# A change to a kernel

A Trainium2 kernel in raw Bass. Each change is traced through the code before it is run; then its result is given, and at the end why.

## The inputs

From the reference program:

~~~python
kernel_name = 'mk_vit_tower_d4_tok_img1024_r4_1d1927'
~~~

The reference program's inputs, by name, type and shape:

~~~text
x: float32 [16, 3, 96, 96]
L0_tok_cls_token: float32 [1, 1, 256]
L0_tok_cls_pos_embedding: float32 [1, 1, 256]
L0_tok_ln1_g: float32 [768]
L0_tok_ln1_b: float32 [768]
L0_tok_W: float32 [768, 256]
L0_tok_bias: float32 [256]
L0_tok_ln2_g: float32 [256]
L0_tok_ln2_b: float32 [256]
L0_attn_Wq: float32 [256, 256]
L0_attn_bq: float32 [256]
L0_attn_Wk: float32 [256, 256]
L0_attn_bk: float32 [256]
L0_attn_Wv: float32 [256, 256]
L0_attn_bv: float32 [256]
L0_attn_Wo: float32 [256, 256]
L0_attn_bo: float32 [256]
L0_attn_Weq: float32 [256, 256]
L0_attn_beq: float32 [256]
L0_attn_Wek: float32 [256, 256]
L0_attn_bek: float32 [256]
L0_attn_amp_w: float32 [16, 256]
L0_attn_amp_b: float32 [16]
L0_attn_ph_w: float32 [16, 256]
L0_attn_ph_b: float32 [16]
L0_attn_mix_w: float32 [16, 16, 16]
L0_attn_mix_b: float32 [16, 16]
L0_attn_ln_g: float32 [256]
L0_attn_ln_b: float32 [256]
L0_ffn_router_weight: float32 [16, 256]
L0_ffn_router_bias: float32 [16]
L0_ffn_gate_up_proj: float32 [16, 256, 512]
L0_ffn_gate_up_bias: float32 [16, 512]
L0_ffn_down_proj: float32 [16, 256, 256]
L0_ffn_down_bias: float32 [16, 256]
L1_attn_wq: float32 [2, 256, 128]
L1_attn_wk: float32 [2, 256, 128]
L1_attn_wv: float32 [2, 256, 128]
L1_attn_wo: float32 [2, 128, 256]
L1_ffn_Wr: float32 [256, 8]
L1_ffn_W1: float32 [8, 256, 352]
L1_ffn_W2: float32 [8, 256, 352]
L1_ffn_W3: float32 [8, 352, 256]
L2_attn_Wq: float32 [256, 256]
L2_attn_bq: float32 [256]
L2_attn_Wk: float32 [256, 256]
L2_attn_bk: float32 [256]
L2_attn_Wv: float32 [256, 256]
L2_attn_bv: float32 [256]
L2_attn_Wo: float32 [256, 256]
L2_attn_bo: float32 [256]
L2_ffn_w_ln1: float32 [256]
L2_ffn_w_ln2: float32 [256]
L2_ffn_W_kvd: float32 [256, 64]
L2_ffn_W_qd: float32 [256, 64]
L2_ffn_W_ku: float32 [64, 128]
L2_ffn_W_qu: float32 [64, 128]
L2_ffn_W_vu: float32 [64, 256]
L2_ffn_W_ropeq: float32 [64, 128]
L2_ffn_W_ropek: float32 [256, 128]
L2_ffn_W_o: float32 [256, 256]
L2_ffn_Wg_s: float32 [256, 256]
L2_ffn_Wu_s: float32 [256, 256]
L2_ffn_Wd_s: float32 [256, 256]
L2_ffn_Wg_r: float32 [7, 256, 256]
L2_ffn_Wu_r: float32 [7, 256, 256]
L2_ffn_Wd_r: float32 [7, 256, 256]
L2_ffn_W_router: float32 [256, 7]
L2_ffn_routing_bias: float32 [7]
L3_attn_in_proj_weight: float32 [768, 256]
L3_attn_in_proj_bias: float32 [768]
L3_attn_out_proj_weight: float32 [256, 256]
L3_attn_out_proj_bias: float32 [256]
L3_ffn_router_w: float32 [8, 256]
L3_ffn_w1: float32 [8, 256, 1024]
L3_ffn_w2: float32 [8, 1024, 256]
~~~

## The kernel

This version passes the check below. Parts that the changes do not touch are left out, as marked.

~~~python
from contextlib import ExitStack
import numpy as np
import concourse.bass as bass
from concourse import mybir
F32 = mybir.dt.float32
F32R = mybir.dt.float32r
U32 = mybir.dt.uint32
ALU = mybir.AluOpType
ACT = mybir.ActivationFunctionType
AX = mybir.AxisListType
P = 128
IMAGES, SEQ, D = 16, 37, 256
# ... lines 13 to 15 left out
TILES = -(-TOKENS // P)
# ... lines 17 to 25 left out
REP = 3
# ... lines 27 to 36 left out
def offsets(parts):
    at, out = 0, {}
    for name, width in parts:
        out[name] = (at, width)
        at += width
    return out, at
# ... lines 43 to 53 left out
WEIGHT_AT, FIRST_COLS = offsets(WEIGHTS["tok"] + WEIGHTS["l0"])
# ... lines 55 to 57 left out
for layer in ("l1", "l3"):
    WEIGHT_AT.update({n: (FIRST_COLS + at, width) for n, (at, width) in offsets(WEIGHTS[layer])[0].items()})
WEIGHT_ROOM = FIRST_COLS + max(offsets(WEIGHTS[layer])[1] for layer in ("l1", "l3"))
COL_AT, COL_COLS = offsets([
    ("ln1_g", PK), ("ln1_b", PK), ("l0_bq", 2), ("l0_bk", 2), ("l0_beq", 2), ("l0_bek", 2), ("l0_bv", 2),
    ("l2_bq", 2), ("l2_bk", 2), ("w_ln1", 2), ("w_ln2", 2), ("l3_bq", 2), ("l3_bk", 2)])
ROW_AT, ROW_COLS = offsets([
# ... lines 65 to 67 left out
CONST_AT, CONST_COLS = offsets([
    ("ident", P), ("half", 2), ("minus_half", 2), ("ones", P), ("before", P), ("headmask", HPT), ("headmask4", 4), ("vmask37", HEADS), ("vmask16", HEADS),
# ... lines 70 to 76 left out
def constants():
# ... lines 78 to 80 left out
    c["ident"] = np.eye(P, dtype=f)
# ... lines 82 to 145 left out
def ordered(eng, sem, start=0):
    count = [0]
    def signal(ins):
        ins.then_inc(sem, 1)
        count[0] += 1
    def wait():
        eng.wait_ge(sem, start + count[0])
# ... lines 153 to 155 left out
    return link, signal, wait, count
def spread(ap, pattern, shape, **sizes):
    return ap.rearrange(pattern, **sizes).broadcast_to(shape)
def pipeline(eng, total, late, step, first=None):
    def has(m):
        return not isinstance(m, int) or 0 <= m < total
# ... lines 162 to 169 left out
def build(nc, a, out):
    with ExitStack() as ctx:
# ... lines 172 to 186 left out
        ps = ctx.enter_context(nc.psum_tensor("ps", [P, 8, 512], F32))
        w_sb = sb("w_sb", [P, WEIGHT_ROOM])
        col_sb = sb("col_sb", [P, COL_COLS])
        row_sb = sb("row_sb", [P, ROW_COLS])
        const_sb = sb("const_sb", [P, CONST_COLS])
        h = sb("h", [P, TILES, D])
        xn = sb("xn", [P, TILES, D])
        x_fm = sb("x_fm", [P, KT, PADDED])
        v_dram = nc.dram_tensor("v_scratch", [PADDED, D], F32).ap()
        x_dram = nc.dram_tensor("x_scratch", [PADDED, D], F32).ap()
        def weight(name, k=KT):
            at, width = WEIGHT_AT[name]
            return w_sb[:, at:at + width].rearrange("p (k n) -> p k n", k=k)
        def col(name, i=0, n=1):
            at = COL_AT[name][0] + i
            return col_sb[:, at:at + n]
        def row(name, n=None):
            at, width = ROW_AT[name]
            return row_sb[:, at:at + (n or width)]
        def const(name):
            at, width = CONST_AT[name]
            return const_sb[:, at:at + width]
        ident = const("ident")
        loaded = {n: sem(f"loaded_{n}") for n in [*WEIGHTS, "cols", "tok_rows", "rows", "ident", "consts"]}
        norm = {n: sem(f"norm_{n}") for n in ("chain", "var", "rstd", "normed", "turned", "copied_a", "copied_v")}
# ... lines 212 to 217 stand in the diff
            t0, t1 = tiles
            n = src.shape[2] // parts
            for t in range(t0, t1):
                for q in range(parts):
                    signal(dve.bn_stats(stats[:, t, q, :], src[:, t, q * n:(q + 1) * n]))
            wait()
            for t in range(t0, t1):
                signal(dve.bn_aggr(mv[:, t, :], stats[:, t, 0:parts, :]))
            wait()
            ve = ve[:, t0:t1]
            if rms:
                link(dve.tensor_tensor(ve, mv[:, t0:t1, 0], mv[:, t0:t1, 0], ALU.mult))
                dve.tensor_tensor(ve, ve, mv[:, t0:t1, 1], ALU.add).then_inc(s_var, 1)
            else:
                dve.tensor_scalar(ve, mv[:, t0:t1, 1], EPS, None, ALU.add).then_inc(s_var, 1)
        def group_power(pool, bufs, tiles, root, s_rstd):
            _, _, ve, r = bufs
            t0, t1 = tiles
            power = const("half" if root else "minus_half")[:, 0:t1 - t0]
            pool.tensor_tensor(r[:, t0:t1], ve[:, t0:t1], power, ALU.pow).then_inc(s_rstd, 1)
        def norm_parts(src, dst, rms=False, scale=None):
            n = done["norms"]
            done["norms"] += 1
# ... lines 241 to 243 left out
            def vector(dve, ready=lambda dve, g: None):
                link, signal, wait, count = ordered(dve, norm["chain"], done["chain"])
# ... lines 246 to 264 left out
                done["chain"] += count[0]
# ... lines 266 to 276 left out
            def tensor(pe):
                for t in range(TILES):
                    pe.wait_ge(norm["normed"], TILES * n + t + 1)
                    for k in range(KT):
                        o = ps[:, 2 * k + t // 4, (t % 4) * P:(t % 4 + 1) * P]
                        mm = pe.transpose(o, dst[:, t, k * P:(k + 1) * P], ident)
                    if t >= 3:
                        mm.then_inc(norm["turned"], 1)
            def scalar(act):
                for part, (c0, c1) in enumerate(((0, 512), (512, PADDED))):
                    act.wait_ge(norm["turned"], 2 * n + part + 1)
                    act.activation(x_fm[:, 0, c0:c1], ps[:, part, 0:c1 - c0], ACT.Copy,
                                   scale=1.0 if scale is None else col(scale, 0)).then_inc(norm["copied_a"], 1)
            return vector, gpsimd, tensor, scalar
        def normalise(src, dst, rms=False, scale=None):
            vector, gpsimd, tensor, scalar = norm_parts(src, dst, rms, scale)
            with nc.Block() as block:
                @block.vector
                def _(dve):
                    vector(dve)
                @block.gpsimd
                def _(pool):
                    gpsimd(pool)
                @block.tensor
                def _(pe):
                    tensor(pe)
# ... lines 303 to 311 stand in the diff
            width = sum(WEIGHT_FROM[parts[-1][0]]) - at
            sp.dma_start(w_sb[:, to:to + width], a["weights"][:, at:at + width]).then_inc(loaded[layer], 16)
        l0_width, l3_width = 3 * KT * D, 4096
        expert_w = sb("expert_w", [P, 2, 4096])
        s_w = [sem("expert_w0"), sem("expert_w1")]
        fetched = [0, 0]
        def fetch(sp, name, width, e, u):
            sp.dma_start(expert_w[:, u, 0:width], a[name][bass.ds(e, 1), :, :].rearrange("e p n -> p (e n)"))\
                .then_inc(s_w[u], 16)
        def tokens():
            with ExitStack() as st:
                pat = sb("pat", [P, TILES, PATCH_DIM], where=st)
                pat_n = sb("pat_n", [P, TILES, PATCH_DIM], where=st)
                pat_fm = sb("pat_fm", [P, PK, PADDED], where=st)
                fixed = sb("tok_fixed", [P, TILES, D], where=st)
                s_pat = [sem(f"tok_pat{t}") for t in range(TILES)]
                s_chain, s_var, s_rstd, s_normed, s_turned, s_fm, s_fm_v, s_mm, s_fix, s_var2, s_rstd2, s_gain = (
                    sem(f"tok_{n}") for n in ("chain", "var", "rstd", "normed", "turned", "fm", "fm_v", "mm", "fix",
                                              "var2", "rstd2", "gain"))
                vector, gpsimd, tensor, scalar = norm_parts(h, xn)
                ACT_K = 4
                with nc.Block() as block:
                    @block.sync
# ... lines 335 to 343 left out
                    def _(act):
                        act.dma_start(const_sb[:, 0:FIRST_CONST], a["consts"][:, 0:FIRST_CONST])\
                            .then_inc(loaded["ident"], 16)
# ... lines 347 to 362 left out
                    def _(pool):
# ... lines 364 to 366 left out
                        pool.wait_ge(loaded["ident"], 16)
# ... lines 368 to 381 left out
                    def _(pe):
                        def turn(t):
                            if t == 0:
                                pe.wait_ge(loaded["ident"], 16)
# ... lines 386 to 389 left out
                            for k in range(PK):
                                o = ps[:, 2 * (t % 2) + k // ACT_K, (k % ACT_K) * P:(k % ACT_K + 1) * P]
                                mm = pe.transpose(o, pat_n[:, t, k * P:(k + 1) * P], ident)
# ... lines 393 to 409 left out
                    def _(dve):
                        link, signal, wait, count = ordered(dve, s_chain)
# ... lines 412 to 490 left out
        def placed_values(tag, where):
# ... lines 492 to 498 left out
            def place(sp, heads):
                src = v_dram[0:TOKENS, :].rearrange("(b j) (h d) -> j b h d", j=SEQ, h=HEADS)
                sp.wait_ge(s_clear, 2)
                for hd in heads:
                    at = hd % REP * SEQ
                    for j0, j1 in ((0, WIDE), (WIDE, SEQ)):
                        sp.dma_start(v_bd[at + j0:at + j1, :, hd, 0:HD], src[j0:j1, :, hd, :]).then_inc(s_placed, 16)
            return v_bd, s_clear, s_placed, clear, place
        def attend(tag, placed, later, ctx_fm, q_fm, k_fm, eq_fm=None, ek_fm=None, mask=None, mask_op=None, scale=1.0):
            pairs = IMAGES // 2
# ... lines 509 to 515 left out
            with ExitStack() as st:
# ... lines 517 to 524 left out
                s_kbd, s_scores, s_read, s_soft, s_shift, s_probs, s_pt, s_pfm, s_av, s_ctx, s_ct, s_ctfm, s_norm, \
# ... lines 526 to 529 left out
                def bank(n, m):
                    return 2 * m if second else 2 * (n % 2)
                with nc.Block() as block:
# ... lines 533 to 536 left out
                    def _(pool):
                        pool.memset(probs[:, :, HEADS * SEQ:], 0.0).then_inc(s_pad, 1)
                        for n in range(pairs):
# ... lines 540 to 552 left out
                    def _(act):
                        act.preload_act_table(ACT.Exp)
                        for n in range(pairs + 3):
                            if 0 <= n - 1 < pairs:
# ... lines 557 to 573 left out
                            if n < pairs:
                                act.wait_ge(s_shift, n + 1)
                                if n >= 2:
                                    act.wait_ge(s_pt, n - 1)
                                act.activation(probs[:, n % 2, 0:HEADS * SEQ],
                                               shifted[:, n % 2, :, :].rearrange("p h j -> p (h j)"),
                                               ACT.Exp, scale=scale).then_inc(s_probs, 1)
                    @block.tensor
                    def _(pe):
                        pe.wait_ge(s_pad, 1)
                        for n in range(pairs + 3):
                            if n < pairs:
                                pe.wait_ge(s_kbd, (n + 1) * 2 * NMM)
                                if n >= SETS:
                                    pe.wait_ge(s_read, n - SETS + 1)
                                for m, fm in enumerate((q_fm, eq_fm)[:NMM]):
                                    for k in range(KT):
                                        for s in range(2):
                                            for r in range(2):
                                                c = (2 * n + s) * SEQ
                                                mm = pe.matmul(
                                                    ps[64 * s:64 * s + 64, bank(n, m) + r,
                                                       k * QUAD * SEQ:(k + 1) * QUAD * SEQ],
                                                    fm[64 * r:64 * r + 64, k, c:c + 64],
                                                    k_bd[64 * r:64 * r + 64, n % 2, s, m, k, :, :]
                                                    .rearrange("p h j -> p (h j)"), start=True, stop=True)
# ... lines 600 to 605 stand in the diff
                                for b in range(BLOCKS):
                                    mm = pe.transpose(ps[0:K3, 4 + b // 4, (b % 4) * P:(b % 4 + 1) * P],
                                                      probs[:, e % 2, b * K3:(b + 1) * K3], ident)
# ... lines 609 to 614 stand in the diff
                                for k in range(KT):
                                    mm = pe.transpose(ps[:, 7, k * P:k * P + PAIR],
                                                      ctx_tm[0:PAIR, e % 2, k * HPT:(k + 1) * HPT, :]
                                                      .rearrange("p h d -> p (h d)"), ident[0:PAIR, 0:PAIR])
                                mm.then_inc(s_ct, 1)
                            if 0 <= n - 2 < pairs:
                                e = n - 2
                                pe.wait_ge(s_pfm, 2 * e + 2)
                                if e == 0:
                                    pe.wait_ge(s_placed, 2 * 16 * HEADS)
                                if e >= 1:
                                    pe.wait_ge(s_ctx, e)
                                for b in range(BLOCKS):
                                    nh = min(REP, HEADS - REP * b)
                                    for s in range(2):
                                        rows = 64 if s == 0 else SEQ
                                        mm = pe.matmul(
                                            ps[64 * s:64 * s + rows, 6,
                                               b * REP * (HD + 1):(b * REP + nh) * (HD + 1)],
                                            p_fm[0:K3, e % 2, b, 64 * s:64 * s + rows],
# ... lines 635 to 640 stand in the diff
                        out3 = ps[0:PAIR, 6, 0:HEADS * (HD + 1)].rearrange("p (h d) -> p h d", h=HEADS)
                        def scores(n, m):
                            return ps[:, bank(n, m):bank(n, m) + 2, 0:HPT * SEQ].rearrange("p r (h j) -> p r h j", h=HPT)
                        link, _, _, _ = ordered(dve, s_soft)
                        for n in range(pairs + 2):
                            if n < pairs:
                                u = n % 2
                                raw = shifted[:, u, :, :].rearrange("p (r h) j -> p r h j", r=2)
                                dve.wait_ge(s_scores, n + 1)
                                if n >= 2:
                                    dve.wait_ge(s_probs, n - 1)
                                if second:
                                    e4 = e_sc[:, :, :].rearrange("p (r h) j -> p r h j", r=2)
                                    link(dve.tensor_tensor(e4, scores(n, 1), mask4, ALU.mult))
                                    dve.tensor_tensor(raw, scores(n, 0), e4, ALU.add).then_inc(s_read, 1)
                                else:
                                    dve.tensor_tensor(raw, scores(n, 0), mask4, mask_op).then_inc(s_read, 1)
                                dve.wait_ge(s_read, n + 1)
                                link(dve.tensor_reduce(top[:, u, :], shifted[:, u, :, :], AX.X, ALU.max))
                                dve.tensor_tensor(shifted[:, u, :, :], shifted[:, u, :, :],
                                                  spread(top[:, u, :], "p (h o) -> p h o", [P, HEADS, SEQ], o=1),
                                                  ALU.subtract).then_inc(s_shift, 1)
                            if 0 <= n - 2:
# ... lines 664 to 672 left out
        def project(tag, layer, jobs, v_terms, v_bias=None, v_tm=None, pads=(), between=None, prepare=None, then=None, split=None,
                    layers=()):
            rot = jobs[0][1] is not None
            swap = jobs[0][1] == "swap"
            both = rot and not swap
# ... lines 678 to 683 left out
            with ExitStack() as st:
# ... lines 685 to 688 left out
                swapped = sb(f"{tag}_swapped", [P, 2, HALF], where=st) if swap else None
                s_swap = sem(f"{tag}_swap", st)
                s_unit, s_v, s_vout, s_vd, s_pads, s_t, s_sum = (
                    sem(f"{tag}_{n}", st) for n in ("unit", "v", "vout", "vd", "pads", "t", "sum"))
                s_free = [sem(f"{tag}_free{i}", st) for i in range(slots)]
                with nc.Block() as block:
                    @block.tensor
                    def _(pe):
                        pe.wait_ge(loaded[layer], 16)
                        for t in range(TILES):
                            if t >= 4:
                                pe.wait_ge(s_vout, t - 3)
                            for k, (w, src) in enumerate(v_terms):
                                mm = pe.matmul(ps[:, 4 + t % 4, 0:D], src[:, t * P:(t + 1) * P], w,
                                               start=(k == 0), stop=(k == len(v_terms) - 1))
                            mm.then_inc(s_v, 1)
                        for i, ((terms, rterms, _, _, _, _), half) in enumerate(units):
                            slot = i % slots
                            if i >= slots:
                                pe.wait_ge(s_free[slot], i // slots)
                            c0 = half * HALF
                            for b, part in enumerate((terms, rterms) if both else (terms,)):
                                for k, (w, src) in enumerate(part):
                                    mm = pe.matmul(ps[:, slot * (2 if both else 1) + b, 0:HALF], w,
                                                   src[:, c0:c0 + HALF], start=(k == 0), stop=(k == len(part) - 1))
                            mm.then_inc(s_unit, 1)
                            if between is not None and i == 3:
# ... lines 716 to 721 stand in the diff
                        for t in range(TILES):
                            dve.wait_ge(s_v, t + 1)
                            src = ps[:, 4 + t % 4, 0:D]
                            if v_bias is None:
                                dve.tensor_copy(v_tm[:, t, :], src).then_inc(s_vout, 1)
                            else:
                                dve.tensor_tensor(v_tm[:, t, :], src, v_bias, ALU.add).then_inc(s_vout, 1)
                        def turned(i, b):
                            (_, _, _, _, cos, sin), _ = units[i]
                            slot = i % slots
                            src = ps[:, slot * 2 + b, 0:HALF] if both else ps[:, slot, 0:HALF]
                            if swap and b:
                                dve.wait_ge(s_swap, 2 * (i + 1))
                                src = swapped[:, i % 2, :]
                            dve.tensor_tensor(
                                (t1, t2)[b][:, i % RING, :].rearrange("p (i j) -> p i j", j=SEQ),
                                src.rearrange("p (i j) -> p i j", j=SEQ),
                                spread((cos, sin)[b], "p (a j) -> p a j", [P, HALF // SEQ, SEQ], a=1), ALU.mult)\
                                .then_inc(s_free[slot] if b else s_t, 1)
                        for i, ((_, _, dst, bias, _, _), half) in enumerate(units):
                            slot, c0 = i % slots, half * HALF
                            if rot:
                                dve.wait_ge(s_unit, i + 1)
# ... lines 745 to 751 left out
                                if swap and i == len(units) - 1:
# ... lines 753 to 762 left out
                    def _(act):
                        if split is not None:
                            split[-2](act)
                        if not rot:
# ... lines 767 to 773 left out
                        if swap:
# ... lines 775 to 783 left out
                    def _(pool):
# ... lines 785 to 790 left out
                        if rot:
# ... lines 792 to 800 left out
                    def _(sp):
                        for name in layers:
                            load(sp, name)
                        if own_v:
                            for t in range(TILES):
                                sp.wait_ge(s_vout, t + 1)
# ... lines 807 to 817 left out
        def project_out(tag, ctx_fm, w_name, bias, target, norm_args, affine=None, to=None):
            two = affine is not None or to is not None
            vector, gpsimd, tensor, scalar = norm_parts(*norm_args)
            with ExitStack() as st:
                s_mm, s_add, s_bias, s_var, s_rstd, s_off = (
                    sem(f"{tag}_{n}", st) for n in ("omm", "oadd", "obias", "ovar", "orstd", "ooff"))
                with nc.Block() as block:
# ... lines 825 to 852 left out
                    def _(dve):
                        link, signal, wait, count = ordered(dve, s_add)
# ... lines 855 to 887 left out
        def mix_values(st, v_fm, v_tm):
# ... lines 889 to 923 left out
            def vector(dve, i):
# ... lines 925 to 942 left out
                if 0 <= t < TILES:
                    link = steps["chain"][0]
                    bank = ps[:, 5 + t % 3, :]
# ... lines 946 to 948 left out
                    link(dve.tensor_tensor(bank, bank, row("l0_mixb"), ALU.add))
                    dve.tensor_tensor(
                        sup[:, t % 2, :, :, :, :].rearrange("p k i h d -> p (k i h) d"),
                        bank.rearrange("p (n d) -> p n d", d=HD),
# ... lines 953 to 970 left out
        def attend_wide(replica, ctx_fm, q_fm, k_fm, scale):
            pairs = IMAGES // 2
            units = pairs * KT
            with ExitStack() as st:
                v_img, s_v = replica
                shifted = sb("l1_shifted", [P, 2, units // 2, SEQ], where=st)
                top = sb("l1_top", [P, 2, units // 2], where=st)
                total = sb("l1_total", [P, units], where=st)
                p_fm = sb("l1_p_fm", [P, units, PAIR], where=st)
                ctx_tm = sb("l1_ctx_tm", [P, pairs, D], where=st)
                s_scores, s_chain, s_probs, s_pt, s_pfm, s_av, s_ctx, s_ct, s_ctfm, s_total = (
                    sem(f"l1_{n}", st) for n in ("scores", "chain", "probs", "pt", "pfm", "av", "ctx",
                                                 "ct", "ctfm", "total"))
                with nc.Block() as block:
                    @block.tensor
                    def _(pe):
                        for q in range(2):
                            for p in range(4 * q, 4 * q + 4):
                                for hd in range(KT):
                                    for s in range(2):
                                        c = (2 * p + s) * SEQ
                                        mm = pe.matmul(
                                            ps[64 * s:64 * s + 64, q, ((p % 4) * 2 + hd) * SEQ:((p % 4) * 2 + hd + 1) * SEQ],
# ... lines 994 to 999 stand in the diff
                                mm = pe.transpose(ps[0:SEQ, 2 + b, i * P:(i + 1) * P],
                                                  shifted[:, n // 8, n % 8, :], ident)
                            mm.then_inc(s_pt, 1)
                        pe.wait_ge(s_v, 2 * 16)
                        for b in range(4):
                            pe.wait_ge(s_pfm, b + 1)
                            for i in range(4):
                                n = 4 * b + i
                                for s in range(2):
                                    rows = 64 if s == 0 else SEQ
                                    mm = pe.matmul(ps[64 * s:64 * s + rows, (6 + b) % 8, i * P:(i + 1) * P],
                                                   p_fm[0:SEQ, n, 64 * s:64 * s + rows],
                                                   v_img[0:SEQ, 2 * (n // 2) + s, (n % 2) * P:(n % 2 + 1) * P],
                                                   start=True, stop=True)
                            mm.then_inc(s_av, 1)
                        for b in range(4):
                            pe.wait_ge(s_ctx, b + 1)
                            for i in range(4):
                                n = 4 * b + i
                                mm = pe.transpose(ps[:, 2 + b, i * P:i * P + PAIR],
# ... lines 1020 to 1025 stand in the diff
                        for q in range(2):
                            dve.wait_ge(s_scores, q + 1)
                            sc = ps[:, q, 0:8 * SEQ].rearrange("p (n j) -> p n j", j=SEQ)
                            link(dve.tensor_tensor(sc, sc, spread(const("causal"), "p (a j) -> p a j",
                                                                        [P, 8, SEQ], a=1), ALU.add))
                            link(dve.tensor_reduce(top[:, q, :], sc, AX.X, ALU.max))
                            signal(dve.tensor_tensor(shifted[:, q, :, :], sc,
                                                           spread(top[:, q, :], "p (n o) -> p n o", [P, 8, SEQ], o=1),
                                                           ALU.subtract))
                        for q in range(2):
                            dve.wait_ge(s_probs, q + 1)
                            signal(dve.tensor_reduce(total[:, 8 * q:8 * q + 8], shifted[:, q, :, :], AX.X, ALU.add))
                        wait()
                        link(dve.reciprocal(total[:, :], total[:, :]))
                        for b in range(4):
                            dve.wait_ge(s_av, b + 1)
                            dve.tensor_tensor(
                                ctx_tm[0:PAIR, 2 * b:2 * b + 2, :].rearrange("p a (h d) -> p (a h) d", h=KT),
                                ps[0:PAIR, (6 + b) % 8, :].rearrange("p (n d) -> p n d", n=4),
                                spread(total[0:PAIR, 4 * b:4 * b + 4], "p (n o) -> p n o", [PAIR, 4, P], o=1),
                                ALU.mult).then_inc(s_ctx, 1)
                    @block.scalar
                    def _(act):
                        for q in range(2):
# ... lines 1050 to 1064 left out
        def placed_across(where):
            groups, S = L3_GROUPS, IMAGES
            parts = ((0, 8), (8, 20), (20, SEQ))
            v_bd = sb("l3a_v_bd", [P, 4 * groups, KT, HPT, HD + 1], where=where)
            s_clear = sem("l3a_clear", where)
            s_placed = [sem(f"l3a_placed{i}", where) for i in range(len(parts))]
            def clear(pool):
                pool.memset(v_bd[:, 0:8, :, :, 0:HD], 0.0).then_inc(s_clear, 1)
                pool.memset(v_bd[:, 8:, :, :, 0:HD], 0.0).then_inc(s_clear, 1)
                pool.tensor_copy(v_bd[:, :, :, :, HD].rearrange("p b k h -> p b (k h)"),
                                 spread(const("vmask16"), "p (a h) -> p a h", [P, 4 * groups, HEADS], a=1))\
# ... lines 1076 to 1086 left out
        def attend_across(placed, ctx_fm, q_fm, k_fm, scale):
            groups, S = L3_GROUPS, IMAGES
# ... lines 1089 to 1091 left out
            with ExitStack() as st:
# ... lines 1093 to 1112 left out
                with nc.Block() as block:
# ... lines 1114 to 1117 left out
                    def _(pool):
# ... lines 1119 to 1125 left out
                        pipeline(pool, groups, 0, step)
                    @block.scalar
                    def _(act):
# ... lines 1129 to 1132 left out
                        def step(n, u, r, has):
                            if isinstance(n, int) and n == 0:
# ... lines 1135 to 1144 left out
                            if has(n - 2):
                                act.wait_ge(s_ct, n - 1)
                                real = 4 if not isinstance(n, int) or n - 2 < groups - 1 else SEQ - 4 * (groups - 1)
# ... lines 1148 to 1153 left out
                                               ACT.Exp, scale=scale).then_inc(s_probs, 1)
                        pipeline(act, groups, 2, step)
                    @block.tensor
                    def _(pe):
                        def step(n, u, r, has):
                            v = 1 - u
                            if has(n - 1):
                                pe.wait_ge(s_probs, n)
                                if has(n - 2):
                                    pe.wait_ge(s_pfm, n - 1)
                                for k in range(KT):
                                    mm = pe.transpose(ps[:, 4, k * P:(k + 1) * P],
                                                      probs[:, v, k * P:(k + 1) * P], ident)
                                mm.then_inc(s_pt, 1)
                            if has(n):
                                pe.wait_ge(s_stage, n + 1)
                                pe.wait_ge(s_kbd, (n + 1) * ON_POOL)
                                pe.wait_ge(s_kbd_v, (n + 1) * (4 - ON_POOL))
                                if has(n - 1):
                                    pe.wait_ge(s_shift, n)
                                for c in range(4):
                                    for k in range(KT):
                                        mm = pe.matmul(ps[32 * c:32 * c + 32, k, 0:HPT * S], q_st[:, u, k, c, :],
                                                       k_bd[:, u, c, k, :, :].rearrange("p h j -> p (h j)"),
# ... lines 1178 to 1183 stand in the diff
                                    mm = pe.transpose(ps[:, 7, k * P:(k + 1) * P],
                                                      ctx_tm[:, u, k * HPT:(k + 1) * HPT, :]
                                                      .rearrange("p h d -> p (h d)"), ident)
                                mm.then_inc(s_ct, 1)
                            if has(n - 1):
                                pe.wait_ge(s_pfm, n)
                                if isinstance(n, int) and n == 1:
                                    pe.wait_ge(s_clear, 3)
                                    pe.wait_ge(s_placed[0], 16 * HPT)
                                if isinstance(n, int) and n == 3:
                                    pe.wait_ge(s_placed[1], 16 * HPT)
                                if isinstance(n, int) and n == 6:
                                    pe.wait_ge(s_placed[2], 16 * HPT)
                                for c in range(4):
                                    for k in range(KT):
                                        mm = pe.matmul(
                                            ps[32 * c:32 * c + 32, 6, k * HPT * (HD + 1):(k + 1) * HPT * (HD + 1)],
                                            p_fm[:, v, k, 32 * c:32 * c + 32],
                                            v_bd[:, bass.ds((n - 1) * 4 + c, 1), k, :, :]
                                            .rearrange("p a h d -> p (a h d)"),
# ... lines 1204 to 1209 stand in the diff
                        out3 = ps[:, 6, 0:HEADS * (HD + 1)].rearrange("p (h d) -> p h d", h=HEADS)
                        for u in range(2):
                            dve.memset(q_st[:, u, :, :, :], 0.0).then_inc(s_zero, 1)
                        def step(n, u, r, has):
                            if isinstance(n, int) and n == 0:
                                for c in range(ON_POOL, 4):
                                    block_diagonal(dve, 0, 0, c).then_inc(s_kbd_v, 1)
                            if has(n):
                                dve.wait_ge(s_scores, n + 1)
                                t3 = top[:, u, :].rearrange("p (k h) -> p k h", k=KT)
                                dve.tensor_reduce(t3, scores, AX.X, ALU.max).then_inc(s_soft, 1)
                                dve.wait_ge(s_soft, n + 1)
                                dve.tensor_tensor(shifted[:, u, :, :].rearrange("p (k h) j -> p k h j", k=KT), scores,
                                                  spread(t3, "p k (h o) -> p k h o", [P, KT, HPT, S], o=1),
                                                  ALU.subtract).then_inc(s_shift, 1)
                                if has(n + 1):
                                    for c in range(ON_POOL, 4):
                                        block_diagonal(dve, n + 1, 1 - u, c).then_inc(s_kbd_v, 1)
                            if has(n - 1):
                                dve.wait_ge(s_av, n)
                                dve.reciprocal(recip[:, u, :], out3[:, :, HD]).then_inc(s_norm, 1)
                                dve.wait_ge(s_norm, n)
                                dve.tensor_tensor(ctx_tm[:, 1 - u, :, :], out3[:, :, 0:HD],
                                                  spread(recip[:, u, :], "p (h o) -> p h o", [P, HEADS, HD], o=1),
                                                  ALU.mult).then_inc(s_ctx, 1)
                        pipeline(dve, groups, 2, step)
# ... lines 1236 to 1270 left out
        def router_of(tag, st, E, top, router, bias, gates, kind):
# ... lines 1272 to 1342 left out
            def break_ties(dve):
# ... lines 1344 to 1354 left out
                count, equal = src[:, :, E:], fronts[2][:, :, E:]
                link(dve.tensor_tensor(count, count, spread(number[:, :], "p (t o) -> p t o", [P, TILES, E], o=1),
                                       ALU.add))
                link(dve.scalar_tensor_tensor(out=equal, in0=count, scalar=float(top), in1=equal, op0=ALU.is_le,
# ... lines 1359 to 1373 left out
        def first_split(tag, mt, where, clipped=False):
# ... lines 1375 to 1379 left out
            def high(act):
                act.wait_ge(s_w[0], ready)
                act.activation(up_hi[:, :], expert_w[:, 0, 0:up], ACT.Copy).then_inc(s_whi, 1)
                if clipped:
                    at = up + mt * D
                    act.activation(bias_sb[:, 0, :], expert_w[:, 0, at:at + L0_BIASES], ACT.Copy).then_inc(s_bias, 1)
# ... lines 1386 to 1390 left out
        def experts(tag, w_in, E, mt, gates, routing, split, clipped=False, down_b=None, residual=None, shared=None,
# ... lines 1392 to 1399 left out
            with ExitStack() as st:
# ... lines 1401 to 1415 left out
                def wa(part, u, which, k, m):
                    at = which * up_w + k * mt * P + m * P
                    return part[u][:, at:at + P]
                with nc.Block() as block:
# ... lines 1420 to 1436 left out
                    def _(pool):
# ... lines 1438 to 1450 left out
                        def step(n, u, r, has):
                            if has(n) and not (isinstance(n, int) and n == 0):
# ... lines 1453 to 1466 left out
                    def _(pe):
# ... lines 1468 to 1475 left out
                        def turn_gates(t0, t1):
                            for t in range(t0, t1):
                                mm = pe.transpose(ps[0:E, 7, (t - t0) * P:(t - t0 + 1) * P], gates[:, t, :], ident)
                            mm.then_inc(s_gt, 1)
                        def step(n, u, r, has):
                            if has(n):
                                if isinstance(n, int) and n == 0:
                                    pe.wait_ge(s_xlo, KT)
                                pe.wait_ge(s_wlo, 1 if isinstance(n, int) and n == 0 else n * 2)
# ... lines 1485 to 1498 left out
                            if down_b is not None and isinstance(n, int):
# ... lines 1500 to 1514 left out
                            if has(n - 1):
                                v = 1 - u
                                if isinstance(n, int) and n == 1:
# ... lines 1518 to 1533 left out
                    def _(act):
# ... lines 1535 to 1550 left out
                        def step(n, u, r, has):
                            if has(n) and not (isinstance(n, int) and n == 0):
# ... lines 1553 to 1581 left out
                            if down_b is not None and isinstance(n, int) and n in (2, 3):
# ... lines 1583 to 1588 left out
                    def _(dve):
# ... lines 1590 to 1602 left out
                        def step(n, u, r, has):
                            if has(n):
# ... lines 1605 to 1618 left out
                                for j in range(units):
# ... lines 1620 to 1639 left out
                                    if not clipped and isinstance(n, int) and n == 0:
# ... lines 1641 to 1648 left out
                                    if residual is not None and isinstance(n, int) and n == 1:
# ... lines 1650 to 1652 left out
                            if isinstance(n, int) and n == 1:
# ... lines 1654 to 1660 left out
                            if down_b is not None and isinstance(n, int) and 3 <= n < 6:
# ... lines 1662 to 1684 left out
        def tiled_experts(tag, w_in, E, top, widths, router, bias=None, clipped=False, down_b=None, following=None):
# ... lines 1686 to 1696 left out
            with ExitStack() as st:
# ... lines 1698 to 1706 left out
                count, ends, starts = (sb(f"{tag}_{n}", [P, E], where=st) for n in ("count", "ends", "starts"))
# ... lines 1708 to 1712 left out
                at = sb(f"{tag}_at", [P, top * TILES], where=st)
# ... lines 1714 to 1760 left out
                pairs = [(i, t) for i in range(top) for t in range(TILES)]
# ... lines 1762 to 1767 left out
                with nc.Block() as block:
# ... lines 1769 to 1827 left out
                    def _(pe):
# ... lines 1829 to 1843 left out
                        stay_awake(pe, 10)
                        pe.wait_ge(s_marks, 2)
                        for j, (i, t) in enumerate(pairs):
                            pe.wait_ge(s_hits, i + 1)
                            mm = pe.matmul(ps[:, 7, 0:2 * NT], hits[0:real[t], i, t, :],
                                           marks[0:real[t], j, :, :].rearrange("p c n -> p (c n)"),
                                           start=(j == 0), stop=(j == len(pairs) - 1))
                        mm.then_inc(s_sums, 1)
                        def down_bias(n):
                            if n in (1, 2):
# ... lines 1854 to 1859 left out
                                for t in range(t0, t1):
                                    mm = pe.transpose(ps[0:E, 7, (t - t0) * P:(t - t0 + 1) * P], gates[:, t, :], ident)
# ... lines 1862 to 1871 left out
                        def turn(n):
# ... lines 1873 to 1875 left out
                            for k in range(KT):
                                mm = pe.transpose(ps[:, 2 + n % 2, k * P:(k + 1) * P],
                                                  xg_tm[:, n % ROWS, k * P:(k + 1) * P], ident)
                            mm.then_inc(s_xt, 1)
                        stay_awake(pe, 10)
# ... lines 1881 to 1917 left out
                        stay_awake(pe, 28)
                        pe.wait_ge(s_ytm, NT)
                        pe.wait_ge(s_diag, len(pairs))
# ... lines 1921 to 1977 left out
                    def _(dve):
# ... lines 1979 to 2061 left out
                        link(dve.tensor_reduce(count[:, :], over[:, :, :], AX.X, ALU.add))
                        link(dve.tensor_tensor(upto[:, :, :], spread(count[:, :], "p (o f) -> p o f", [P, E, E], o=1),
# ... lines 2064 to 2066 left out
                        link(dve.tensor_tensor(starts[:, :], ends[:, :], count[:, :], ALU.subtract))
# ... lines 2068 to 2075 left out
                        link(dve.tensor_reduce(at[:, :].rearrange("p (i t) -> p i t", i=top), picked[:, :, :, :], AX.X,
                                               ALU.add))
                        link(dve.tensor_scalar(nearest[:, :], at[:, :], 1.0 / P, 0.5 - 0.5 / P, ALU.mult, ALU.subtract))
# ... lines 2079 to 2084 left out
                        link(dve.scalar_tensor_tensor(out=row_of[:, :], in0=tile_of[:, :], scalar=-float(P),
                                                      in1=at[:, :], op0=ALU.mult, op1=ALU.add))
# ... lines 2087 to 2105 left out
                        def between(n):
                            if n < len(pairs):
                                dve.tensor_scalar(diag[:, n, :], ident, share[:, n // TILES, n % TILES:n % TILES + 1], None,
# ... lines 2109 to 2154 left out
        def chunked_experts():
# ... lines 2156 to 2165 left out
            pairs = [(i, t) for i in range(top) for t in range(TILES)]
            with ExitStack() as st:
# ... lines 2168 to 2176 left out
                at, nearest, chunk_of, row_of = (sb(f"l3_{n}", [P, top * TILES], where=st)
                                                 for n in ("at", "nearest", "chunk_of", "row_of"))
# ... lines 2179 to 2219 left out
                with nc.Block() as block:
# ... lines 2221 to 2233 left out
                    def _(pe):
# ... lines 2235 to 2250 left out
                        stay_awake(pe, 8)
                        pe.wait_ge(s_marks, 2)
                        pe.wait_ge(s_hits, top)
                        for q in range(2):
                            for j, (i, t) in enumerate(pairs):
                                mm = pe.matmul(ps[0:HCH, 7 - q, 0:2 * E],
                                               hits[0:real[t], i, t, q * HCH:(q + 1) * HCH],
                                               marks[0:real[t], j, :, :].rearrange("p c n -> p (c n)"),
                                               start=(j == 0), stop=(j == len(pairs) - 1))
                            mm.then_inc(s_sums, 1)
                        stay_awake(pe, 10)
                        for n in range(E + 2):
# ... lines 2263 to 2277 left out
                            if n < E:
# ... lines 2279 to 2281 left out
                                for k in range(KT):
                                    for q in (1, 0):
                                        c = k * CHUNK + HALVES[q]
                                        mm = pe.transpose(ps[:, 0, c:c + HCH], xp_tm[:, n % ROWS, q, k * P:(k + 1) * P],
                                                          ident[0:HCH, 0:HCH])
                                mm.then_inc(s_xt, 1)
                            if n >= 2:
# ... lines 2289 to 2292 left out
                                for q in range(2):
                                    for m in range(KT):
                                        mm = pe.transpose(ps[0:HCH, 7, q * D + m * P:q * D + (m + 1) * P],
                                                          y_fm[:, e % 2, m, HALVES[q]:HALVES[q] + HCH], ident)
# ... lines 2297 to 2310 left out
                        stay_awake(pe, 28)
                        pe.wait_ge(s_diag, len(pairs))
# ... lines 2313 to 2334 left out
                    def _(dve):
                        link, signal, wait, count = ordered(dve, s_chain)
# ... lines 2337 to 2362 left out
                        link(dve.tensor_reduce(at[:, :].rearrange("p (i t) -> p i t", i=top), picked[:, :, :, :], AX.X,
                                               ALU.add))
                        link(dve.tensor_scalar(nearest[:, :], at[:, :], 1.0 / CHUNK, 0.5 - 0.5 / CHUNK, ALU.mult,
# ... lines 2366 to 2372 left out
                        link(dve.scalar_tensor_tensor(out=row_of[:, :], in0=chunk_of[:, :], scalar=-float(CHUNK),
                                                      in1=at[:, :], op0=ALU.mult, op1=ALU.add))
# ... lines 2375 to 2400 left out
                        for n in range(E + 2):
# ... lines 2402 to 2421 left out
                            if 1 <= n <= TILES:
                                for j in (2 * n - 2, 2 * n - 1):
                                    i, t = pairs[j]
                                    dve.tensor_scalar(diag[:, j, :], ident, share[:, i, t:t + 1], None, ALU.mult)\
# ... lines 2426 to 2482 left out
        at = WEIGHT_AT["l0_down_b"][0]
        tiled_experts("l0e", "l0_experts", L0_E, L0_TOP, (P, P), weight("l0_router"), row("l0_rb"), clipped=True,
                      down_b=w_sb[0:L0_E, at:at + D], following=("l2_experts", l0_width))
        recycle()
        with ExitStack() as st:
            q_fm, k_fm, ctx_fm = (sb(f"l1_{n}", [P, KT, PADDED], where=st) for n in ("q_fm", "k_fm", "ctx_fm"))
            jobs = []
            for w, dst in (("l1_q", q_fm), ("l1_k", k_fm)):
                for terms, _, d, _, _, _ in plain(w, dst):
                    jobs.append((terms, "swap", d, None, const("cos1"), const("sin1")))
# ... lines 2493 to 2559 left out
def layout(i):
# ... lines 2561 to 2589 left out
    def heads(m, rope, rot=False):
        m = m.reshape(m.shape[0], HEADS, 8)
        if rot:
# ... lines 2593 to 2597 left out
    both = np.where(np.arange(D)[None] % HD < 8, qu, qr)
# ... lines 2599 to 2665 left out
~~~

## The check

Each version is built for the chip and then run in the instruction-level simulator with its race detector on. The run must end, and the outputs must be finite and agree with the reference within bounds. A version can fail by a data race, a semaphore race, a deadlock, NaN or inf, wrong values, a read of memory that it has not written, or a refusal by the build. The simulator fills memory that was never written with NaN and refuses most reads of bytes that still belong to an earlier tile. The race detector takes semaphore waits and drains, with what follows from them, as order. Queue order serves between TensorE's matmuls and transposes, except in the row-tile case below; on another engine it does not order a compute instruction's write after an earlier compute instruction's read, whatever the distance. It also counts as data races, when nothing orders them, two engines on one PSUM bank and 32-partition quadrant, reads included; two matmuls from different row tiles of one tiling mode into one bank and quadrant; and two Pool instructions in which different Q7 cores both read or both write the same 16 partitions, the cores being counted from each operand's start partition. A wait on an engine's compute instruction covers its earlier compute instructions. Most reads of SBUF or PSUM bytes last written under another tensor's name are refused, padding included.

## Change 1, to the kernel above

~~~diff
--- before.py
+++ after.py
@@ -212,6 +212,9 @@
         stat_bufs = {n: (sb(f"{n}_stats", [P, TILES, 2, 6]), sb(f"{n}_mv", [P, TILES, 2]), sb(f"{n}_ve", [P, TILES]),
                          sb(f"{n}_r", [P, TILES])) for n in ("norm", "affine")}
         done = {"norms": 0, "chain": 0}
+        def stay_awake(pe, count, bank=1, at=0):
+            for _ in range(count):
+                pe.matmul(ps[:, bank, at:at + P], ident, ident, start=True, stop=True)
         GROUPS = ((0, 2), (2, 4), (4, TILES))
         def group_stats(dve, link, signal, wait, bufs, src, tiles, s_var, rms=False, parts=1):
             stats, mv, ve, _ = bufs
@@ -303,9 +306,6 @@
                 @block.scalar
                 def _(act):
                     scalar(act)
-        def stay_awake(pe, count):
-            for _ in range(count):
-                pe.matmul(ps[:, 1, 0:P], ident, ident, start=True, stop=True)
         def load(sp, layer):
             parts = WEIGHTS[layer]
             to, at = WEIGHT_AT[parts[0][0]][0], WEIGHT_FROM[parts[0][0]][0]
@@ -600,6 +600,8 @@
                                 mm.then_inc(s_scores, 1)
                             if 0 <= n - 1 < pairs:
                                 e = n - 1
+                                if n == pairs:
+                                    stay_awake(pe, 7, 7, 256)
                                 pe.wait_ge(s_probs, e + 1)
                                 if e >= 1:
                                     pe.wait_ge(s_pfm, 2 * e)
@@ -609,6 +611,8 @@
                                 mm.then_inc(s_pt, 1)
                             if 0 <= n - 3:
                                 e = n - 3
+                                if n > pairs:
+                                    stay_awake(pe, 3, 7, 256)
                                 pe.wait_ge(s_ctx, e + 1)
                                 if e >= 1:
                                     pe.wait_ge(s_ctfm, e)
@@ -635,6 +639,7 @@
                                             v_bd[0:K3, 2 * e + s, b * REP:b * REP + nh, :]
                                             .rearrange("p h d -> p (h d)"), start=True, stop=True)
                                 mm.then_inc(s_av, 1)
+                        stay_awake(pe, 4, 7, 256)
                     @block.vector
                     def _(dve):
                         mask4 = spread(mask, "p (a b j) -> p a b j", [P, 2, HPT, SEQ], a=1, b=1)
@@ -716,6 +721,9 @@
                                 pe.wait_ge(s_vout, TILES)
                                 pe.wait_ge(s_pads, len(pads))
                             other_stage("pe", pe, i)
+                        if rot:
+                            pe.wait_ge(s_vout, TILES)
+                            stay_awake(pe, 4 if swap is False else 14, 7)
                     @block.vector
                     def _(dve):
                         dve.wait_ge(loaded["rows"], 16)
@@ -994,6 +1002,8 @@
                                             q_fm[:, hd, c:c + 64], k_fm[:, hd, c:c + SEQ], start=True, stop=True)
                             mm.then_inc(s_scores, 1)
                         for b in range(4):
+                            if b in (0, 2):
+                                stay_awake(pe, 3, 7)
                             pe.wait_ge(s_probs, b // 2 + 1)
                             for i in range(4):
                                 n = 4 * b + i
@@ -1020,6 +1030,7 @@
                                                   ctx_tm[0:PAIR, n // 2, (n % 2) * P:(n % 2 + 1) * P],
                                                   ident[0:PAIR, 0:PAIR])
                             mm.then_inc(s_ct, 1)
+                        stay_awake(pe, 5, 6)
                     @block.vector
                     def _(dve):
                         link, signal, wait, count = ordered(dve, s_chain)
@@ -1178,6 +1189,8 @@
                                                        start=True, stop=True)
                                 mm.then_inc(s_scores, 1)
                             if has(n - 2):
+                                if isinstance(n, int) and n >= groups:
+                                    stay_awake(pe, 2, 7, 256)
                                 pe.wait_ge(s_ctx, n - 1)
                                 pe.wait_ge(s_ctfm, n - 1)
                                 for k in range(KT):
@@ -1204,6 +1217,7 @@
                                             start=True, stop=True)
                                 mm.then_inc(s_av, 1)
                         pipeline(pe, groups, 2, step, first=8)
+                        stay_awake(pe, 4, 7, 256)
                     @block.vector
                     def _(dve):
                         scores = ps[:, 0:2, 0:HPT * S].rearrange("p k (h j) -> p k h j", h=HPT)
~~~

### Trace

1. The diff, in order.
 - `stay_awake` moves up and takes `bank=1, at=0`. It writes `ps[:, bank, at:at+128]` from `ident`, on 128 partitions. The old definition goes.
 - `attend`, turn of probabilities: at `n == pairs`, 7 matmuls into bank 7, columns 256:384.
 - `attend`, turn of contexts: at `n > pairs`, 3 matmuls, same place, before the waits on `s_ctx` and `s_ctfm`.
 - `attend`, after the loop: 4 matmuls, same place.
 - `project`, end of the PE stream: if `rot`, a wait `s_vout >= TILES`, then 4 or 14 matmuls into bank 7, columns 0:128.
 - `attend_wide`: 3 matmuls into bank 7 at `b` 0 and 2; 5 into bank 6 at the end.
 - `attend_across`: 2 matmuls into bank 7, columns 256:384, at integer `n >= groups`; 4 more after the pipeline.
 - No semaphore is created and no increment added.

2. The helper. Is it defined before every use, and are its operands legal? It now stands before `norm_parts` and the nested functions, so the name resolves. The remaining calls, such as `stay_awake(pe, 10)` and `stay_awake(pe, 28)`, take the defaults bank 1, columns 0:128, as before. `ident` is 128x128 F32 in SBUF. The output is 128 fp32 columns; 256+128 = 384 <= 512, inside one 2 KiB bank. Nothing reads these outputs. The constants were loaded and waited for in the token stage. The helper itself stands.

3. `start=True` in bank 7. Could clearing bits spoil a neighbour in columns 0:256? Those columns hold transposes, `ps[:, 7, k * P:k * P + PAIR]`, one complete write per column. The Trainium skill's PSUM page says that only bits and not data are cleared by `first_mm`. Nothing there accumulates across instructions, so the values survive.

4. `attend_wide`. Scores use banks 0 and 1, probability transposes `2 + b` = 2..5, values `(6 + b) % 8` = 6, 7, 0, 1, context transposes 2..5.
 - At `b` 0 and 2 of the first loop bank 7 has no reader yet in this block; the first is DVE after `s_av >= 2`. The value matmuls into bank 7 come later on the same PE queue, with full 128-row filler before them and no overlap in need.
 - TensorE tiles: the value matmuls read partitions 0:37 while the filler uses all 128 rows; these are sizes of tile in one in-order queue, and the printed lines show no second row tile at offset 64 into bank 7.
 - Bank 6 at the end: DVE reads it for `b` = 0 and increments `s_ctx`. PE has waited `s_ctx >= 4` in the last trip, and the last transposes use bank 5. ACT reads banks 2..5 only by the printed writes. Bank 6 is free; this place closes.

5. `project`. Bank 7 is written for `t` = 3 alone: TOKENS is 16 x 37 = 592, TILES is 5, and `4 + t % 4` gives 4, 5, 6, 7, 4. DVE's read of it increments `s_vout`, and the new wait asks for 5, all five increments, which the DVE loop provides before its unit loop. That wait cannot hang, because the `s_v` increments all come earlier on PE. Could `other_stage` leave a reader on bank 7, as `mix_values` takes `5 + t % 3`? Which call passes it together with `rot` is left out, so this one stays open.

6. `attend`, final filler. `pairs` = 8, and the loop runs `n` = 0..10. At `n` = 10 the scores block is off, `n - 1` = 9 is off, `n - 3` = 7 is on: PE waits `s_ctx >= 8` and `s_ctfm >= 7`, transposes context 7 into `ps[:, 7, ...]`, and issues `mm.then_inc(s_ct, 1)`, making `s_ct` 8. Then `n - 2` = 8 fails `< pairs`. The loop ends, and the next PE instruction is `stay_awake(pe, 4, 7, 256)`.
 Who reads bank 7 after `s_ct` = 8? The contexts must reach `ctx_fm` in SBUF, signalled by `s_ctfm`. GpSimd and DMA have no PSUM route, so the reader is ACT or DVE, on all 128 partitions of bank 7. Its lines are left out, but the semaphores that PE waits on name it. Does PE wait for `s_ctfm >= 8` before the filler? No: the last wait on it is for 7, covering copies 0..6. Copy 7 and the filler both follow the same transposes, with nothing between them.

7. Do disjoint columns save it? The transposes fill at most 0:229 (128 + 101), the filler 256:384. The bytes do not meet. The Trainium skill's PSUM page states that a collision is by bank and 32-partition quadrant, whatever the columns, and the check counts two engines on one bank and quadrant as a data race, reads included. The filler covers all four quadrants. The suspicion therefore holds.

8. The earlier `attend` places. At `n` = 7 PE transposes context 4 (`s_ct` = 5) after waiting `s_ctfm >= 4`. Then the value block for `e` = 5 waits `s_pfm >= 12` and `s_ctx >= 5`; neither is an increment of copy 4, and `s_ctx` 5 was already needed. At `n` = 8 the 7 matmuls come before `pe.wait_ge(s_probs, 8)`, so copy 4 may still be reading. At `n` = 9 the 3 matmuls come before `s_ctfm >= 5`... correction: at `n` = 9, `e` is 6 and the wait is `s_ctfm >= 6`, standing after the filler, so copy 5 is unordered unless a left-out ACT order meets `s_pfm >= 14`. At `n` = 10 it is copy 6, by the same reading.

9. `attend_across`. The filler at `n >= groups` stands ahead of `pe.wait_ge(s_ctfm, n - 1)`, which is exactly the wait guarding bank 7 from the previous copy. After `pipeline(...)` the last transposes' copy has no wait either: the final trip has no `has(n - 1)` work to wait on. Same conflict.

10. Weighing. Numbers are not altered, no wait lacks its increments, and operands are legal. The `attend` block ends with a PE write to bank 7 next to a read of bank 7 released by the same `s_ct` increment, ordered by no semaphore on any schedule; the mid-loop fillers are likely to be met even sooner. The forecast is a data race of the PSUM-bank kind.

Verdict before the run: it fails with a data race (chance of passing: 5 in 100).

### Result

The version failed with a data race.

~~~text
PsumBankConflict: PSUM bank conflict (core 0): PE WRITE(ps) and the earlier Activation READ(ps) both use PSUM bank 7, partitions 0-31, and nothing orders them: the earlier instruction is Activation instruction #67 and engine PE is only synchronized with Activation instructions through #64.
Prior Instruction I-789 : ACT Activation wait:S[l0a_ct]>=5 out=[dt.float32@l0_ctx_fm_set+296:[[1280, 128], [640, 2], [1, 74]]] in=[dt.float32@ps_set+3584:[[4096, 128], [64, 4], [1, 37]], 0, 1, 0] func=ActivationFunctionType.Copy  update:S[l0a_ctfm]++1
Current Instruction I-1107 :  PE Matmult out=[dt.float32@ps_set+3840:[[4096, 128], [1, 128]]] in=[dt.float32@const_sb_set:[[2809, 128], [1, 128]], dt.float32@const_sb_set:[[2809, 128], [1, 128]]] start_tensor_calc=True stop_tensor_calc=True tile_size=(128, 128) tile_position=(0, 0) 
~~~

## Trying a fix

Step 8 found this: I-1107 is the PE filler at `n == pairs`, I-789 is ACT copy 4 (`s_ctfm` to 5), and PE is synchronized with ACT only through #64. Steps 6 and 9 give the remaining places. Each needs bank 7's copy awaited, or a bank already drained.

~~~diff
--- before.py
+++ after.py
@@ -602,4 +602,5 @@
                                 e = n - 1
                                 if n == pairs:
+                                    pe.wait_ge(s_ctfm, n - 3)
                                     stay_awake(pe, 7, 7, 256)
                                 pe.wait_ge(s_probs, e + 1)
@@ -613,4 +614,5 @@
                                 e = n - 3
                                 if n > pairs:
+                                    pe.wait_ge(s_ctfm, e)
                                     stay_awake(pe, 3, 7, 256)
                                 pe.wait_ge(s_ctx, e + 1)
@@ -640,5 +642,5 @@
                                             .rearrange("p h d -> p (h d)"), start=True, stop=True)
                                 mm.then_inc(s_av, 1)
-                        stay_awake(pe, 4, 7, 256)
+                        stay_awake(pe, 4, 4, 256)
                     @block.vector
                     def _(dve):
@@ -1191,4 +1193,5 @@
                             if has(n - 2):
                                 if isinstance(n, int) and n >= groups:
+                                    pe.wait_ge(s_ctfm, n - 1)
                                     stay_awake(pe, 2, 7, 256)
                                 pe.wait_ge(s_ctx, n - 1)
@@ -1218,5 +1221,5 @@
                                 mm.then_inc(s_av, 1)
                         pipeline(pe, groups, 2, step, first=8)
-                        stay_awake(pe, 4, 7, 256)
+                        stay_awake(pe, 4, 4, 256)
                     @block.vector
                     def _(dve):
~~~

The waits cover every earlier copy of bank 7. The final fillers use bank 4, whose last reads the `s_pfm` waits before the value matmuls cover. The new risk is a hang at `s_ctfm >= 5`, if copy 4 stood behind `s_pt >= 8`; numbers #64 and #67 likely place it in ACT's turn 7, which needs only `s_pt >= 7`. The `project` filler of step 5 could still hide a second fault in a later layer. Chance of passing: 85 in 100.

The patched version passed the check.

The run confirms that the waits and the move to bank 4 remove the conflict and bring no hang; the patched version was not run on a chip. The patch cures the fault and keeps every filler. It gives up the overlap of the mid-loop fillers with the pending copies. ACT's turn 7 was a guess at left-out lines, and the pass shows only that the wait is met. The `attend_across` hunks were not tested alone.

## Why change 1 failed

The deciding rule is bank and 32-partition quadrant, not columns. The check and the PSUM page of the Trainium skill agree. Before the change the transposes of the contexts were the only PE writes to bank 7 in `attend`, and from the second pair on each stood behind `pe.wait_ge(s_ctfm, e)`.

A chip would be harmed too when the accesses overlap: that page gives `PSUM_COLLISION`, status 1004 and mostly wrong data for the colliding reader, here the copied context.

The trace in hindsight. The forecast was right. Steps 6, 7 and 8 decided it: PE has not yet waited for the copy out of bank 7 at the filler, and disjoint columns do not help. Step 10 rightly held the mid-loop fillers likelier to be met first.

Step 6 inferred the reader from left-out lines, and the message shows it is ACT. Step 5's doubt about `other_stage` and step 4's places are kept unchanged in the patched version, which settles them for the check. Step 9 named a second conflict in `attend_across`, resting partly on left-out lines; no run showed it. It is too broad at `n == groups`: there PE has already waited for `s_probs >= n`. By the printed order the Exp that gives this count stands after ACT's `has(n - 2)` block of the turn before, so the wait covers the previous copy if the left-out lines hold that copy in this block. The fillers at `n > groups` and after the pipeline have no such wait. The patched version puts the mid-loop filler there behind `s_ctfm` and the final one in bank 4, whose last transposes are followed by `pe.wait_ge(s_pfm, n)`.

To carry over. When filler matmuls are added to a PSUM bank, find the accesses of other engines to that bank and the quadrants written, reads and writes alike, and check that semaphores order each of them before or after the filler. For an earlier access, a wait on that instruction or on a later compute instruction of the same engine serves. Free columns in the same bank and quadrant protect nothing.
